# A change to a kernel

A Trainium2 kernel in raw Bass. Each change is traced through the code before it is run; then its result is given, and at the end why.

## The inputs

From the reference program:

~~~python
kernel_name = 'mk_adaln_ffn_d1_seqx_r2_6d4edf'
~~~

The reference program's inputs, by name, type and shape:

~~~text
x: float32 [2, 2048, 512]
cond_64: float32 [2, 64]
mask_BxS_bf1: bool [2, 2048]
L0_cond_g_norm: float32 [512]
L0_cond_Wq: float32 [512, 1024]
L0_cond_Wkv: float32 [512, 128]
L0_cond_q_scale: float32 [64]
L0_cond_k_scale: float32 [64]
L0_cond_null_attn_bias: float32 [16]
L0_cond_w0: float32 [1, 512]
L0_cond_b0: float32 [512]
L0_cond_g0: float32 [512]
L0_cond_w1: float32 [512, 512]
L0_cond_b1: float32 [512]
L0_cond_g1: float32 [512]
L0_cond_w2: float32 [512, 16]
L0_cond_b2: float32 [16]
L0_cond_Wout: float32 [1024, 512]
L0_cond_g_out: float32 [512]
L0_ffn_packed_weight: int32 [65536]
L0_ffn_weight_scale: float32 [1]
L0_ffn_bias: float32 [512]
~~~

## The kernel

This version passes the check below. Parts that the changes do not touch are left out, as marked.

~~~python
from contextlib import ExitStack
import concourse.bass as bass
from concourse import mybir
from concourse.alu_op_type import AluOpType as ALU
F32 = mybir.dt.float32
F16 = mybir.dt.float16
BF16 = mybir.dt.bfloat16
I32 = mybir.dt.int32
U8 = mybir.dt.uint8
ACT = mybir.ActivationFunctionType
AX = mybir.AxisListType
P = 128
B = 2
S = 2048
D = 512
H = 16
DH = 64
KC = D // P
NT = S // P
NB = S // 512
# ... lines 21 to 26 stand in the diff
HEADROOM = 16.0
MASKED = -30000.0
LEAD = 256
TABW = LEAD + S
TW = S + P
# ... lines 32 to 37 stand in the diff
    top += top % 2
    def step(s, known):
        for stage, lag in stages:
            if not known or 0 <= s - lag < n:
                yield stage, lag
    for s in range(top):
        for stage, lag in step(s, True):
            stage(s - lag, (s - lag) % 2)
    with eng.Fori(0, (n - top) // 2) as i:
# ... lines 47 to 52 left out
def build(nc, x, cond, mask, g_norm, Wq, Wkv, q_scale, k_scale, null_bias, w0, b0, g0, w1, b1, g1,
          w2, b2, Wout, g_out, packed, w_scale, f_bias, out):
    table = nc.dram_tensor("bias_table", (H, TABW), F32, kind="Internal").ap()
    with ExitStack() as ctx:
        def sb(name, shape, dt):
            return ctx.enter_context(nc.sbuf_tensor(name, shape, dt))
        def sem(name):
            return ctx.enter_context(nc.semaphore(name))
        ps = ctx.enter_context(nc.psum_tensor("ps", [P, 8, 512], F32))
        ident = sb("ident", [P, P], F32)
        ident16 = sb("ident16", [P, P], F16)
        identb = sb("identb", [P, P], BF16)
        flip = sb("flip", [P, P], F32)
        flip16 = sb("flip16", [P, P], F16)
# ... lines 67 to 75 left out
        dequant = sb("dequant", [P, 1], F32)
        qs_b = sb("qs_b", [P, DH], F32)
        qk_scale = sb("qk_scale", [P, DH], F32)
        null_v = sb("null_v", [P, VW], F32)
        null_kT = sb("null_kT", [P, 2], F16)
        null_shift = sb("null_shift", [P, H], F32)
        mask8 = sb("mask8", [P, B * NT], U8)
        maskf = sb("maskf", [P, B * NT], F32)
        qo = sb("qo", [P, H, S // 2], F32)
# ... lines 85 to 93 stand in the diff
        def carve(region, *shape):
            n = 1
            for s in shape:
                n *= s
            a = region[:, cursor[0]:cursor[0] + n]
            cursor[0] += n
            if len(shape) == 2:
                return a.rearrange("p (a b) -> p a b", a=shape[0])
            if len(shape) == 3:
                return a.rearrange("p (a b c) -> p a b c", a=shape[0], b=shape[1])
            return a
        x_in = carve(work, 2, D)
        xn = carve(work, 2, D)
        xT = carve(work, 2, KC, P)
        q_sb = carve(work, 2, PROJ + 1)
        v_mask = carve(work, 2, VW)
        sq = carve(work, QKW)
        qn = carve(work, 2, QKW)
        qhl = carve(work, 2, H * DH).bitcast(F16).rearrange("p a (h w) -> p a h w", w=P)
# ... lines 113 to 118 stand in the diff
        rstd = sb("rstd", [P, 2, 1], F32)
        ss = sb("ss", [P, 2, H + 1], F32)
# ... lines 121 to 128 stand in the diff
        oT = carve(work, 2, 2 * KC, P)
        zn = carve(work, D)
        y = carve(work, 2, D)
        y1 = carve(work, D)
        y2 = carve(work, D)
        yq = carve(work, 2, D // 2).bitcast(BF16)
        yT = carve(work, 2, D // 2).bitcast(BF16).rearrange("p u (c r) -> p u c r", c=KC)
        x_re = carve(work, 2, D)
        xb = carve(work, 2, D)
        o_fin = carve(work, 2, D)
        assert cursor[0] <= 11328
# ... lines 140 to 145 left out
        cursor[0] = 0
        w1_sb = carve(flat, KC, D)
        w2_sb = carve(flat, KC, H)
        w0_b, b0_b, g0_b, b1_b, g1_b = (carve(flat, D) for _ in range(5))
        hid = carve(flat, 2, 2, D)
        hid_n = carve(flat, 2, D)
        hid_g = carve(flat, 2, 2, D)
        hid_s = carve(flat, 2, 2, D)
        hidT = carve(flat, 2, 2, D).rearrange("p l u (c r) -> p l u c r", c=KC)
        assert cursor[0] <= H * S // 2
        cursor[0] = 11328 - 7 * D
        packed_sb = carve(work, D).bitcast(I32)
        tern_i = carve(work, KC, D).bitcast(I32)
        tern = carve(work, KC, D // 2).bitcast(BF16)
# ... lines 160 to 163 left out
        bias_t = probs[0:H, :, :, :].rearrange("p a b c -> p (a b c)")[:, 0:TABW]
# ... lines 165 to 173 left out
        nk_b = sb("nk_b", [P, DH], F32)
        nk_w = sb("nk_w", [P, DH], F32)
# ... lines 176 to 178 left out
        nk_n = sb("nk_n", [P, DH], F32)
        nk_hl = sb("nk_hl", [P, 4, DH], F16)
        ld_mlp, ld_tern, ld_proj, ld_out, ld_mask = (sem(n) for n in (
            "ld_mlp", "ld_tern", "ld_proj", "ld_out", "ld_mask"))
        consts = sem("consts")
        tern_chain, tern_ready, tern_turned, tern_copied = (sem(n) for n in (
            "tern_chain", "tern_ready", "tern_turned", "tern_copied"))
        setup_chain, null_done, null_rs, null_turned = (sem(n) for n in (
            "setup_chain", "null_done", "null_rs", "null_turned"))
        wg_done = sem("wg_done")
        M = [{n: sem(f"m{l}_{n}") for n in ("h", "st", "mv", "ve", "rstd", "n", "g", "s", "T", "Tc", "mm")}
             for l in range(2)]
        bias_row, bias_chain, bias_done, shift_mm, null_shift_ok, table_stored = (sem(n) for n in (
            "bias_row", "bias_chain", "bias_done", "shift_mm", "null_shift_ok", "table_stored"))
        x_ld, c_xr, c_out = ([sem(f"{n}{u}") for u in range(2)] for n in ("x_ld", "c_xr", "c_out"))
        b_st, b_mv, b_ve, b_rstd, b_xn, b_xT, b_xTc, b_proj, b_qc, b_sq, b_ss, b_ssm, b_rinv = (
            sem(n) for n in ("b_st", "b_mv", "b_ve", "b_rstd", "b_xn", "b_xT", "b_xTc",
                             "b_proj", "b_qc", "b_sq", "b_ss", "b_ssm", "b_rinv"))
# ... lines 197 to 204 stand in the diff
        c_y1, c_y2, c_yq, c_yT, c_yTc, c_f, c_xb, c_fin = (sem(n) for n in (
            "c_y1", "c_y2", "c_yq", "c_yT", "c_yTc", "c_f", "c_xb", "c_fin"))
        CB = 2 * NP
        passed = sem("passed")
        def alone(eng):
            eng.sem_inc(passed, 1)
        block = ctx.enter_context(nc.Block())
        @block.sync
        def _(sp):
            for s in c_out:
                sp.sem_inc(s, 16)
            sp.sem_inc(tab_ld, 16)
# ... lines 217 to 219 left out
            for dst, src in ((w0_b, w0[0, :]), (b0_b, b0), (g0_b, g0), (b1_b, b1), (g1_b, g1),
                             (nb_b[:, :], null_bias), (qs_b[:, :], q_scale), (qk_scale[:, :], k_scale),
                             (nk_b[:, :], cond[0, :]), (ws_b[:, :], w_scale)):
                sp.dma_start(dst, bc(src)).then_inc(ld_mlp, 16)
# ... lines 224 to 227 left out
            sp.dma_start(wqkv[:, :, 0:H * DH], Wq.rearrange("(c p) n -> p c n", p=P)).then_inc(ld_proj, 16)
            sp.dma_start(wqkv[:, :, H * DH:PROJ], Wkv.rearrange("(c p) n -> p c n", p=P)).then_inc(ld_proj, 16)
            sp.dma_start(gn[:, :], g_norm.rearrange("(c p) -> p c", p=P),
                         allow_slow_non_contiguous=True).then_inc(ld_proj, 16)
            sp.dma_start(null_v[:, 0:DH], bc(cond[1, :])).then_inc(ld_proj, 16)
# ... lines 233 to 240 left out
            with sp.Fori(0, B) as b:
                sp.wait_ge(c_fin, NT * b + 2)
                alone(sp)
                def load_x(t, u):
                    sp.wait_ge(b_xn, NT * b + t + 1)
                    alone(sp)
                    sp.dma_start(x_in[:, u, :], x[b, bass.ds(t * P, P), :]).then_inc(x_ld[u], 16)
                skewed(sp, NT, [(load_x, 0)])
                with sp.Fori(0, H // 2) as h2:
                    for u in range(2):
                        h = h2 * 2 + u
                        sp.wait_ge(biased, (b * H + h - 1) * NP + CB)
                        sp.wait_ge(tab_ld, 16 * (b * H + h) + 16)
                        alone(sp)
                        src = bass.AP(table.tensor, h * TABW + 1, [[1, P], [1, TW]])
                        sp.dma_start(tab[:, u * TW:(u + 1) * TW], src).then_inc(tab_ld, 16)
                sp.wait_ge(expd, (b + 1) * H * NP)
                alone(sp)
                def reload_x(t, u):
                    sp.wait_ge(c_xb, NT * b + t + 1)
                    alone(sp)
                    sp.dma_start(x_re[:, u, :], x[b, bass.ds(t * P, P), :]).then_inc(c_xr[u], 16)
                def store(t, u):
                    sp.wait_ge(c_fin, NT * b + t + 1 + 2)
                    alone(sp)
                    sp.dma_start(out[b, bass.ds(t * P, P), :], o_fin[:, u, :]).then_inc(c_out[u], 16)
                skewed(sp, NT, [(reload_x, 0), (store, 3)])
            for u in range(2):
# ... lines 269 to 275 stand in the diff
            pool.affine_select(out=ident[:, :], in_=ident[:, :], compare_op=ALU.not_equal, fill=1.0,
                               base=0, pattern=[[-1, P]], channel_multiplier=1).then_inc(consts, 1)
            pool.memset(flip[:, :], 0.0).then_inc(consts, 1)
            pool.wait_ge(consts, 3)
            pool.affine_select(out=flip[:, :], in_=flip[:, :], compare_op=ALU.not_equal, fill=1.0,
                               base=1 - P, pattern=[[1, P]], channel_multiplier=1).then_inc(consts, 1)
            pool.wait_ge(consts, 4)
            pool.tensor_copy(flip16[:, :], flip[:, :]).then_inc(consts, 1)
# ... lines 284 to 290 left out
            pool.memset(null_v[:, DH:VW], 1.0).then_inc(consts, 1)
# ... lines 292 to 294 left out
            def m_power(layer):
                def f(t, u):
                    s = M[layer]
# ... lines 298 to 302 left out
            def m_gain(layer):
                def f(t, u):
                    s = M[layer]
                    pool.wait_ge(s["n"], t + 1 + 2)
                    pool.wait_ge(s["s"], t + 1)
                    pool.tensor_tensor(hid_g[:, layer, u, :], hid_n[:, layer, :], (g0_b, g1_b)[layer],
                                       ALU.mult).then_inc(s["g"], 1)
# ... lines 310 to 312 left out
            with pool.Fori(0, B) as b:
# ... lines 314 to 321 left out
                def b_low(t, u):
                    pool.wait_ge(b_hi, 2 * (NT * b + t + 1))
                    pool.tensor_tensor(qhl[:, u, :, DH:P],
                                       qn[:, u, 0:H * DH].rearrange("p (h d) -> p h d", d=DH),
                                       qhl[:, u, :, 0:DH], ALU.subtract).then_inc(b_lo, 1)
                    pool.tensor_tensor(khl[:, u, 2:4, :],
                                       kn[:, u, :].unsqueeze(1).to_broadcast([P, 2, DH]),
                                       khl[:, u, 0:2, :], ALU.subtract).then_inc(b_lo, 1)
                skewed(pool, NT, [(b_power, 0), (b_length, 4), (b_low, 4)])
                def null_part(h, i):
                    n = (b * H + h) * NB + i
                    pool.wait_ge(o_added, n + 1)
                    pool.tensor_tensor(
# ... lines 335 to 357 stand in the diff
                    alone(pool)
                    pool.tensor_copy(o_stage[:, u, :].rearrange("p (h d) -> p h d", d=DH),
                                     o_all[:, :, bass.ds(t, 1), :].squeeze(2)).then_inc(c_stage, 1)
                def c_power(t, u):
                    pool.wait_ge(c_ve, NT * b + t + 1)
                    pool.tensor_tensor(rstd[:, u, :], ve[:, u, :], minus_half[:, 0:1],
                                       ALU.pow).then_inc(c_rstd, 1)
                def c_gain(t, u):
                    pool.wait_ge(c_zn, NT * b + t + 1 + 2)
                    pool.wait_ge(c_y1, NT * b + t + 1)
                    pool.tensor_tensor(y[:, u, :], zn, gout_b[:, :], ALU.mult).then_inc(c_y, 1)
                def c_resid(t, u):
                    pool.wait_ge(c_xr[u], 8 * (NT * b + t - u) + 16)
                    pool.wait_ge(c_fin, NT * b + t + 1)
                    pool.tensor_tensor(xb[:, u, :], x_re[:, u, :], fbias_b[:, :], ALU.add).then_inc(c_xb, 1)
                skewed(pool, NT, [(c_power, 3), (stage_o, 0), (c_gain, 3), (c_resid, 6)])
        @block.scalar
        def _(act):
            act.wait_ge(consts, 12)
            def m_silu(layer):
                def f(t, u):
                    s = M[layer]
# ... lines 380 to 383 left out
            def m_copy(layer):
                def f(t, u):
                    s = M[layer]
                    act.wait_ge(s["T"], t + 1 + 2)
                    act.wait_ge(s["mm"], t + 1)
                    act.copy(hidT[:, layer, u, :, :], ps[:, layer, :].rearrange("p (c r) -> p c r", c=KC)
                             ).then_inc(s["Tc"], 1)
                return f
            act.sem_inc(M[0]["s"], 2)
            act.sem_inc(M[1]["s"], 2)
            act.sem_inc(M[0]["Tc"], 1)
            act.sem_inc(M[1]["Tc"], 1)
            act.sem_inc(b_qc, 3)
# ... lines 397 to 402 stand in the diff
            with act.Fori(0, B) as b:
                def b_xt(t, u):
                    g = NT * b + t
                    act.wait_ge(b_xT, g + 1 + 2)
                    act.wait_ge(b_proj, 3 * g + 3)
                    act.copy(xT[:, u, :, :], ps[:, 0, :].rearrange("p (c r) -> p c r", c=KC)
                             ).then_inc(b_xTc, 1)
                def b_q(t, u):
# ... lines 411 to 413 left out
                    for n, w in enumerate((512, 512, PROJ - 1024)):
                        act.wait_ge(b_proj, 3 * g + n + 1 + 6)
                        act.copy(q_sb[:, u, 512 * n:512 * n + w], ps[:, 1 + n, 0:w]).then_inc(b_qc, 1)
# ... lines 417 to 419 left out
                def b_high(t, u):
                    g = NT * b + t
                    act.wait_ge(b_qn, g + 1 + 2)
                    act.wait_ge(b_turned, g + 1)
                    act.copy(qhl[:, u, :, 0:DH],
                             qn[:, u, 0:H * DH].rearrange("p (h d) -> p h d", d=DH)).then_inc(b_hi, 1)
                    act.wait_ge(b_kn, g + 1)
                    act.copy(khl[:, u, 0:2, :], kn[:, u, :].unsqueeze(1).to_broadcast([P, 2, DH])
                             ).then_inc(b_hi, 1)
# ... lines 429 to 434 stand in the diff
                    g = NT * b + t
                    act.wait_ge(b_snd, g + 1 + 1)
                    act.activation(p_null[:, bass.ds(t, 1), :].squeeze(1), sn[:, u, :], ACT.Exp
                                   ).then_inc(b_pn, 1)
                skewed(act, NT, [(b_xt, 2), (b_turn, 5), (b_null, 8), (b_high, 4), (b_q, 3)])
                def exps(h, k):
# ... lines 441 to 451 stand in the diff
                        act.wait_ge(c_T, g + 1 + 2)
                        act.wait_ge(c_z, g + 1)
                        act.copy(oT[:, u, 4 * n:4 * n + 4, :],
                                 ps[:, n, :].rearrange("p (c r) -> p c r", c=KC)).then_inc(c_Tc, 1)
                def c_yturn(t, u):
                    g = NT * b + t
                    act.wait_ge(c_yT, g + 1 + 2)
                    act.wait_ge(c_f, g + 1)
                    act.copy(yT[:, u, :, :], ps[:, 4, 0:256].bitcast(BF16).rearrange("p (c r) -> p c r", c=KC)
# ... lines 461 to 463 left out
        def _(dve):
            for s, n in ((M[0]["n"], 2), (M[1]["n"], 2), (b_xn, 2), (b_v, 2), (b_qn, 2), (b_ss, 1),
                         (b_cd, 1), (b_snd, 1), (biased, CB), (o_added, 2), (c_y1, 2), (c_fin, 2),
                         (c_zn, 2), (c_yq, 1), (M[1]["h"], 2), (bias_row, 2)):
                dve.sem_inc(s, n)
# ... lines 469 to 473 left out
            dve.tensor_scalar(tern, tern_i, 1.0, None, ALU.subtract).then_inc(tern_ready, 1)
            dve.wait_ge(ld_mlp, 16 * 14)
            dve.tensor_tensor(qk_scale[:, :], qk_scale[:, :], qs_b[:, :], ALU.mult).then_inc(setup_chain, 1)
            dve.tensor_tensor(nk_w[:, :], nk_b[:, :], nk_b[:, :], ALU.mult).then_inc(setup_chain, 1)
# ... lines 478 to 480 left out
            dve.tensor_reduce(nk_ss[:, :], nk_w[:, :], AX.X, ALU.add).then_inc(setup_chain, 1)
            dve.wait_ge(setup_chain, 4)
            dve.tensor_scalar(nk_sm[:, :], nk_ss[:, :], 1e-24, UNIT ** -2, ALU.max, ALU.mult
# ... lines 484 to 486 left out
            dve.scalar_tensor_tensor(out=nk_n[:, :], in0=nk_b[:, :], scalar=nk_r[:, 0:1],
                                     in1=qk_scale[:, :], op0=ALU.mult, op1=ALU.mult).then_inc(setup_chain, 1)
            dve.wait_ge(setup_chain, 5)
            two = nk_n[:, :].unsqueeze(1).to_broadcast([P, 2, DH])
            dve.tensor_copy(nk_hl[:, 0:2, :], two).then_inc(setup_chain, 1)
            dve.wait_ge(setup_chain, 6)
            dve.tensor_tensor(nk_hl[:, 2:4, :], two, nk_hl[:, 0:2, :], ALU.subtract).then_inc(setup_chain, 1)
            dve.wait_ge(null_turned, 1)
            dve.tensor_copy(null_kT[:, :], ps[:, 6, :].bitcast(F16).rearrange("p (a r) -> p a r", r=P)
                            [:, 0:2, 0:1].squeeze(2)).then_inc(setup_chain, 1)
            dve.wait_ge(tern_turned, 1)
            for k in range(2):
                dve.tensor_copy(ternT[:, 2 * k:2 * k + 2, :],
                                ps[:, 4 + k, :].bitcast(BF16).rearrange("p (c n) -> p c n", c=2)
                                ).then_inc(tern_copied, 1)
            def m_hidden(layer):
                def f(t, u):
                    s = M[layer]
                    if layer == 0:
                        dve.scalar_tensor_tensor(out=hid[:, 0, u, :], in0=w0_b,
                                                 scalar=pos[:, bass.ds(t, 1)], in1=b0_b,
                                                 op0=ALU.mult, op1=ALU.add).then_inc(s["h"], 1)
                        dve.wait_ge(s["h"], t + 1)
                    else:
                        dve.wait_ge(M[0]["mm"], t + 1 + 2)
                        dve.tensor_tensor(hid[:, 1, u, :], ps[:, 2 + u, :], b1_b, ALU.add).then_inc(s["h"], 1)
# ... lines 513 to 515 left out
                    alone(dve)
                    dve.bn_aggr(m_mv[:, layer, u, :], m_stats[:, layer, :]).then_inc(s["mv"], 1)
                    dve.wait_ge(s["mv"], t + 1)
                    dve.tensor_scalar(m_ve[:, layer, u, :], m_mv[:, layer, u, 1:2], EPS, None, ALU.add
                                      ).then_inc(s["ve"], 1)
                return f
            def m_norm(layer):
                def f(t, u):
                    s = M[layer]
                    dve.wait_ge(s["rstd"], t + 1)
                    dve.wait_ge(s["g"], t + 1)
                    dve.tensor_scalar(hid_n[:, layer, :], hid[:, layer, u, :], m_mv[:, layer, u, 0:1],
                                      m_rstd[:, layer, u, :], ALU.subtract, ALU.mult).then_inc(s["n"], 1)
                return f
            def m_bias(t, u):
                dve.wait_ge(M[1]["mm"], t + 1 + 2)
                dve.tensor_scalar(bias_t[:, bass.ds(t * P + LEAD, P)], ps[0:H, 4 + u, 0:P], b2_c[:, 0:1], None,
                                  ALU.add).then_inc(bias_row, 1)
# ... lines 534 to 539 left out
            dve.scalar_tensor_tensor(out=bmax[:, :], in0=qk_abs[0:H, :], scalar=8.0, in1=bmax2[:, :],
                                     op0=ALU.mult, op1=ALU.add).then_inc(bias_chain, 1)
            dve.wait_ge(bias_chain, 3)
            dve.tensor_scalar(shift[:, :], bmax[:, :], -1.0, HEADROOM, ALU.mult, ALU.add).then_inc(bias_chain, 1)
            dve.wait_ge(bias_chain, 4)
            dve.tensor_scalar(diag[:, :], ident[0:H, 0:H], shift[:, 0:1], None, ALU.mult).then_inc(bias_chain, 1)
            dve.tensor_scalar(bias_t[:, LEAD:TABW], bias_t[:, LEAD:TABW], shift[:, 0:1], None, ALU.add
                              ).then_inc(bias_done, 1)
            dve.wait_ge(shift_mm, 1)
            dve.tensor_tensor(null_shift[:, :], ps[:, 7, 0:H], nb_b[:, :], ALU.add).then_inc(null_shift_ok, 1)
            dve.wait_ge(ld_proj, 16 * 4)
            for c in range(KC):
                dve.tensor_scalar(wqkv[:, c, :], wqkv[:, c, :], gn[:, c:c + 1], None, ALU.mult
# ... lines 553 to 557 left out
            dve.tensor_scalar(dequant[:, :], ws_b[:, :], 1.0 / 127.0, None, ALU.mult).then_inc(setup_chain, 1)
            with dve.Fori(0, B) as b:
                dve.memset(q_sb[:, :, PROJ:PROJ + 1], 1.0).then_inc(ones_set, 1)
                dve.wait_ge(ones_set, b + 1)
                def b_stat(t, u):
# ... lines 563 to 566 left out
                    alone(dve)
                    dve.bn_aggr(mv[:, u, :], stats[:, u, :]).then_inc(b_mv, 1)
                    dve.wait_ge(b_mv, g + 1)
                    dve.tensor_scalar(ve[:, u, :], mv[:, u, 1:2], EPS, None, ALU.add).then_inc(b_ve, 1)
                def b_norm(t, u):
# ... lines 572 to 574 left out
                    dve.tensor_scalar(xn[:, u, :], x_in[:, u, :], mv[:, u, 0:1], rstd[:, u, :],
                                      ALU.subtract, ALU.mult).then_inc(b_xn, 1)
                def b_sum(t, u):
                    g = NT * b + t
                    dve.wait_ge(b_sq, g + 1)
                    dve.tensor_reduce(ss[:, u, :], sq.rearrange("p (h d) -> p h d", d=DH), AX.X, ALU.add
                                      ).then_inc(b_ss, 1)
                    dve.wait_ge(b_ss, g + 1 + 1)
                    dve.tensor_scalar(ssm[:, u, :], ss[:, u, :], 1e-24, UNIT ** -2, ALU.max, ALU.mult
                                      ).then_inc(b_ssm, 1)
                def b_unit(t, u):
                    g = NT * b + t
                    dve.wait_ge(b_qc, 3 * g + 3 + 3)
                    dve.wait_ge(b_turned, g + 1)
                    dve.tensor_scalar(v_mask[:, u, :], q_sb[:, u, QKW:PROJ + 1],
                                      maskf[:, bass.ds(g, 1)], None, ALU.mult).then_inc(b_v, 1)
                    dve.wait_ge(b_rinv, g + 1)
                    dve.wait_ge(b_lo, 2 * g + 2)
                    dve.tensor_tensor(qn[:, u, :].rearrange("p (h d) -> p h d", d=DH),
                                      q_sb[:, u, 0:QKW].rearrange("p (h d) -> p h d", d=DH),
                                      rinv[:, u, :].unsqueeze(2).to_broadcast([P, H + 1, DH]), ALU.mult
                                      ).then_inc(b_qn, 1)
                    dve.wait_ge(b_qn, g + 1 + 2)
                    dve.tensor_tensor(kn[:, u, :], qn[:, u, H * DH:QKW], qk_scale[:, :], ALU.mult
                                      ).then_inc(b_kn, 1)
                def b_turn(t, u):
                    g = NT * b + t
                    dve.wait_ge(b_turned, g + 1 + 2)
                    dve.tensor_copy(qT[:, 8:16, bass.ds(t * P, P)],
                                    ps[:, 5, :].bitcast(F16).rearrange("p (h r) -> p h r", r=P)
                                    ).then_inc(b_cd, 1)
# ... lines 606 to 613 stand in the diff
                    dve.wait_ge(b_sn, g + 1)
                    dve.scalar_tensor_tensor(out=sn[:, u, :], in0=ps[:, 7, 0:H], scalar=SCORE,
                                             in1=null_shift[:, :], op0=ALU.mult, op1=ALU.add
                                             ).then_inc(b_snd, 1)
                skewed(dve, NT, [(b_sum, 4), (b_norm, 1), (b_stat, 0), (b_turn, 5), (b_null, 8), (b_unit, 4)])
                def bias(h, k):
                    n = (b * H + h) * NP + k
                    i, q = PAIRS[k]
                    c0 = 256 if k in LASTS else 0
                    if k == 0:
# ... lines 624 to 653 stand in the diff
                drain(H - 1, NB - 1)
                def c_stat(t, u):
                    g = NT * b + t
                    dve.wait_ge(c_z, g + 1 + 2)
                    dve.bn_stats(stats[:, u, :], ps[:, 2 + u, :]).then_inc(c_st, 1)
                    dve.wait_ge(c_st, g + 1)
                    alone(dve)
                    dve.bn_aggr(mv[:, u, :], stats[:, u, :]).then_inc(c_mv, 1)
                    dve.wait_ge(c_mv, g + 1)
                    dve.tensor_scalar(ve[:, u, :], mv[:, u, 1:2], EPS, None, ALU.add).then_inc(c_ve, 1)
                def c_norm(t, u):
                    g = NT * b + t
                    dve.wait_ge(c_rstd, g + 1)
                    dve.wait_ge(c_y, g + 1)
                    dve.tensor_scalar(zn, ps[:, 2 + u, :], mv[:, u, 0:1], rstd[:, u, :],
                                      ALU.subtract, ALU.mult).then_inc(c_zn, 1)
                def c_quant(t, u):
                    g = NT * b + t
                    dve.wait_ge(c_y, g + 1 + 1)
# ... lines 673 to 677 left out
                    dve.reciprocal(arec[:, :], amx[:, u, :]).then_inc(c_rec, 1)
                    dve.tensor_scalar(rowscale[:, bass.ds(t, 1)], amx[:, u, :], dequant[:, 0:1], None, ALU.mult
                                      ).then_inc(c_rs, 1)
                    dve.wait_ge(c_rec, g + 1)
                    dve.tensor_scalar(ascale[:, :], arec[:, :], 127.0, None, ALU.mult).then_inc(c_as, 1)
                    dve.wait_ge(c_as, g + 1)
                    dve.tensor_scalar(y1, y[:, u, :], ascale[:, 0:1], 127.0, ALU.mult, ALU.min
                                      ).then_inc(c_y1, 1)
                    dve.wait_ge(c_y1, g + 1 + 2)
                    dve.tensor_scalar(y2, y1, -128.0, ROUND, ALU.max, ALU.add).then_inc(c_y2, 1)
                    dve.wait_ge(c_y2, g + 1)
                    dve.wait_ge(c_yT, g + 1)
                    dve.tensor_scalar(yq[:, u, :], y2, ROUND, None, ALU.subtract).then_inc(c_yq, 1)
                def c_final(t, u):
                    g = NT * b + t
                    dve.wait_ge(c_f, g + 1 + 2)
                    dve.wait_ge(c_xb, g + 1 + 2)
                    dve.wait_ge(c_rs, g + 1)
                    dve.wait_ge(c_out[u], 8 * (g - u) + 16)
                    dve.scalar_tensor_tensor(out=o_fin[:, u, :], in0=ps[:, 5 + u, :],
                                             scalar=rowscale[:, bass.ds(t, 1)], in1=xb[:, u, :],
                                             op0=ALU.mult, op1=ALU.add).then_inc(c_fin, 1)
                skewed(dve, NT, [(c_stat, 3), (c_final, 7), (c_quant, 4), (c_norm, 3)])
# ... lines 701 to 707 stand in the diff
            for c in range(KC):
                for s in range(KC):
                    dst = ps[:, 4 + c // 2, :].bitcast(BF16)[:, (c % 2) * D + s * P:(c % 2) * D + (s + 1) * P]
                    last = pe.transpose(dst, tern[:, s, c * P:(c + 1) * P], identb[:, :])
            last.then_inc(tern_turned, 1)
            pe.wait_ge(setup_chain, 7)
            for a in range(2):
                last = pe.transpose(ps[:, 6, :].bitcast(F16)[:, a * P:(a + 1) * P],
                                    nk_hl[:, 2 * a:2 * a + 2, :].rearrange("p a d -> p (a d)"), ident16[:, :])
            last.then_inc(null_turned, 1)
            def m_turn(layer):
                def f(t, u):
                    s = M[layer]
                    pe.wait_ge(s["s"], t + 1 + 2)
                    pe.wait_ge(s["Tc"], t + 1)
                    for c in range(KC):
                        last = pe.transpose(ps[:, layer, c * P:(c + 1) * P],
                                            hid_s[:, layer, u, c * P:(c + 1) * P], ident[:, :])
                    last.then_inc(s["T"], 1)
                return f
            def m_first(t, u):
                pe.wait_ge(M[0]["Tc"], t + 1 + 1)
                pe.wait_ge(M[1]["h"], t + 1)
                for c in range(KC):
                    last = pe.matmul(ps[:, 2 + u, :], hidT[:, 0, u, c, :], w1_sb[:, c, :], start=c == 0,
                                     stop=c == KC - 1)
                last.then_inc(M[0]["mm"], 1)
            def m_second(t, u):
                pe.wait_ge(M[1]["Tc"], t + 1 + 1)
                pe.wait_ge(bias_row, t + 1)
                for c in range(KC):
                    last = pe.matmul(ps[0:H, 4 + u, 0:P], w2_sb[:, c, :], hidT[:, 1, u, c, :], start=c == 0,
                                     stop=c == KC - 1)
                last.then_inc(M[1]["mm"], 1)
# ... lines 742 to 744 left out
            pe.matmul(ps[:, 7, 0:H], ones_h[:, :], diag[:, :], start=True, stop=True).then_inc(shift_mm, 1)
# ... lines 746 to 748 left out
            with pe.Fori(0, B) as b:
                def b_turn_x(t, u):
# ... lines 751 to 753 left out
                    for c in range(KC):
                        last = pe.transpose(ps[:, 0, c * P:(c + 1) * P], xn[:, u, c * P:(c + 1) * P],
                                            ident[:, :])
                    last.then_inc(b_xT, 1)
                def b_project(t, u):
                    g = NT * b + t
                    pe.wait_ge(b_xTc, g + 1 + 1)
                    for n, w in enumerate((512, 512, PROJ - 1024)):
                        pe.wait_ge(b_qc, 3 * g + n + 1)
                        for c in range(KC):
                            last = pe.matmul(ps[:, 1 + n, 0:w], xT[:, u, c, :],
                                             wqkv[:, c, 512 * n:512 * n + w], start=c == 0, stop=c == KC - 1)
                        last.then_inc(b_proj, 1)
                def b_turn_q(t, u):
                    g = NT * b + t
# ... lines 769 to 775 stand in the diff
                    for a in range(2):
                        pe.matmul(ps[:, 6, a * P:(a + 1) * P],
                                  khl[:, u, 2 * a:2 * a + 2, :].rearrange("p a d -> p (a d)"),
                                  flip16[:, :], start=True, stop=True)
                    pe.matmul(ps[:, 6, 2 * P:2 * P + VW], flip[:, :], v_mask[:, u, :], start=True, stop=True
                              ).then_inc(b_turned, 1)
# ... lines 782 to 788 stand in the diff
                            last = pe.matmul(ps[:, 7, h:h + 1], qT[:, h, bass.ds(t * P, P)],
# ... lines 790 to 796 stand in the diff
                    i, q = PAIRS[k]
                    c0 = 256 if k in LASTS else 0
                    pe.wait_ge(biased, n - 1 + CB)
                    for e in range(2):
                        for a in range(2):
                            j = 2 * q + 1 - e
                            last = pe.matmul(ps[:, 2 * (k % 2) + e, c0:512], kT[:, a, j * P:(j + 1) * P],
                                             qT[:, bass.ds(h, 1), 512 * i + c0:512 * i + 512].squeeze(1),
                                             start=a == 0, stop=a == 1)
                    last.then_inc(scored, 1)
                def weigh(h, k):
                    n = (b * H + h) * NP + k
                    i, q = PAIRS[k]
# ... lines 810 to 824 stand in the diff
                        if k >= LAG:
                            weigh(h, k - LAG)
                        elif not first:
                            weigh(h - 1, k - LAG + NP)
                head(0, True)
                with pe.Fori(1, H) as h:
                    head(h, False)
                for k in range(NP - LAG, NP):
                    weigh(H - 1, k)
                def c_turn(t, u):
# ... lines 835 to 837 left out
                    for c in range(2 * KC):
                        last = pe.transpose(ps[:, c // 4, (c % 4) * P:(c % 4 + 1) * P],
                                            o_stage[:, u, c * P:(c + 1) * P], ident[:, :])
                    last.then_inc(c_T, 1)
                def c_project(t, u):
# ... lines 843 to 845 left out
                    for c in range(2 * KC):
                        last = pe.matmul(ps[:, 2 + u, :], oT[:, u, c, :], wout[:, c, :], start=c == 0,
                                         stop=c == 2 * KC - 1)
                    last.then_inc(c_z, 1)
                def c_turn_y(t, u):
# ... lines 851 to 853 left out
                    for c in range(KC):
                        last = pe.transpose(ps[:, 4, 0:256].bitcast(BF16)[:, c * P:(c + 1) * P],
                                            yq[:, u, c * P:(c + 1) * P], identb[:, :])
                    last.then_inc(c_yT, 1)
                def c_ternary(t, u):
# ... lines 859 to 861 left out
                    for c in range(KC):
                        last = pe.matmul(ps[:, 5 + u, :], yT[:, u, c, :], ternT[:, c, :], start=c == 0,
                                         stop=c == KC - 1)
                    last.then_inc(c_f, 1)
# ... lines 866 to 886 left out
~~~

## The check

Each version is built for the chip and then run in the instruction-level simulator with its race detector on. The run must end, and the outputs must be finite and agree with the reference within bounds. A version can fail by a data race, a semaphore race, a deadlock, NaN or inf, wrong values, a read of memory that it has not written, or a refusal by the build. The simulator fills memory that was never written with NaN and refuses most reads of bytes that still belong to an earlier tile.

## Change 1, to the kernel above

~~~diff
--- before.py
+++ after.py
@@ -21,6 +21,7 @@
 QKW = H * DH + DH
 PROJ = QKW + DH
 VW = DH + 1
+VS = 2 * DH + 1
 EPS = 1e-5
 UNIT = 64.0
 SCORE = 8.0 / UNIT ** 2
@@ -32,6 +33,10 @@
 ROUND = 1.5 * 2.0 ** 23
 PAIRS = [(i, q) for i in range(NB) for q in range(2 * i + 2)]
 NP = len(PAIRS)
+RING = 5
+LAG = 3
+DVE_LOW = (3, 7, 11, 15, 18)
+POOL_LOW = tuple(k for k in range(NP) if k not in DVE_LOW)
 LASTS = {PAIRS.index((i, 2 * i + 1)): i for i in range(NB)}
 def skewed(eng, n, stages):
     top = max(lag for _, lag in stages)
@@ -85,9 +90,9 @@
         qT = qo[:, :, :].bitcast(F16)
         o_all = qo[:, :, :].rearrange("p h (t d) -> p h t d", d=DH)
         kT = sb("kT", [P, 2, S], F16)
-        vals = sb("vals", [P, NT, VW], F32)
+        vals = sb("vals", [P, NT, VS], F16)
         p_null = sb("p_null", [P, NT, H], F32)
-        probs = sb("probs", [P, 4, 2, 512], F32)
+        probs = sb("probs", [P, RING, 2, 512], F32)
         tab = sb("tab", [P, 2 * TW], F32)
         work = sb("work", [P, 11328], F32)
         cursor = [0]
@@ -113,6 +118,12 @@
         kn = carve(work, 2, DH)
         khl = carve(work, 2, 2 * DH).bitcast(F16).rearrange("p a (f w) -> p a f w", w=DH)
         assert cursor[0] <= 11328
+        cursor[0] = 0
+        low = carve(work, RING, 512).bitcast(BF16).rearrange("p r (e c) -> p r e c", e=2)
+        high = probs[:, :, :, :].bitcast(BF16).rearrange("p r e (c two) -> p r e c two", two=2)[:, :, :, :, 1]
+        null_tmp = carve(work, 2, 4 * VW)
+        o_part = carve(work, 4, DH)
+        o_sum = carve(work, 2, 4 * DH).rearrange("p u (s d) -> p u s d", s=4)
         stats = sb("stats", [P, 2, 6], F32)
         mv = sb("mv", [P, 2, 2], F32)
         ve = sb("ve", [P, 2, 1], F32)
@@ -121,8 +132,7 @@
         ssm = sb("ssm", [P, 2, H + 1], F32)
         rinv = sb("rinv", [P, 2, H + 1], F32)
         sn = sb("sn", [P, 2, H], F32)
-        null_tmp = sb("null_tmp", [P, 2, 4 * VW], F32)
-        o_sum = sb("o_sum", [P, 2, 4 * VW], F32)
+        denom = sb("denom", [P, 4], F32)
         rec = sb("rec", [P, 2, 4], F32)
         cursor[0] = 0
         o_stage = carve(work, 2, H * DH)
@@ -197,8 +207,10 @@
         ones_set = sem("ones_set")
         b_qn, b_kn, b_v, b_hi, b_lo, b_turned, b_ca, b_cd, b_sn, b_snd, b_pn = (sem(n) for n in (
             "b_qn", "b_kn", "b_v", "b_hi", "b_lo", "b_turned", "b_ca", "b_cd", "b_sn", "b_snd", "b_pn"))
-        tab_ld, scored, biased, expd, pv_done, null_ready, o_added, o_rec, o_stored = (sem(n) for n in (
-            "tab_ld", "scored", "biased", "expd", "pv_done", "null_ready", "o_added", "o_rec", "o_stored"))
+        tab_ld, scored, biased, expd, pv_done, null_ready, o_low, o_added, o_den, o_rec, o_stored = (
+            sem(n) for n in ("tab_ld", "scored", "biased", "expd", "pv_done", "null_ready", "o_low",
+                             "o_added", "o_den", "o_rec", "o_stored"))
+        low_dve, low_pool, b_vh = (sem(n) for n in ("low_dve", "low_pool", "b_vh"))
         c_stage, c_T, c_Tc, c_z, c_st, c_mv, c_ve, c_rstd, c_zn, c_y, c_am, c_amx, c_rec, c_as, c_rs = (
             sem(n) for n in ("c_stage", "c_T", "c_Tc", "c_z", "c_st", "c_mv", "c_ve", "c_rstd", "c_zn",
                              "c_y", "c_am", "c_amx", "c_rec", "c_as", "c_rs"))
@@ -269,7 +281,7 @@
                 sp.wait_ge(c_out[u], 16 * (B * NT // 2) + 16)
         @block.gpsimd
         def _(pool):
-            for s, n in ((M[0]["g"], 1), (M[1]["g"], 1), (b_lo, 4), (o_stored, 2), (c_y, 1), (c_xb, 2)):
+            for s, n in ((M[0]["g"], 1), (M[1]["g"], 1), (b_lo, 4), (c_y, 1), (c_xb, 2)):
                 pool.sem_inc(s, n)
             pool.memset(ident[:, :], 0.0).then_inc(consts, 1)
             pool.wait_ge(consts, 1)
@@ -335,23 +347,22 @@
                         null_tmp[:, i % 2, :].rearrange("p (s d) -> p s d", d=VW),
                         p_null[:, 4 * i:4 * i + 4, bass.ds(h, 1)].to_broadcast([P, 4, VW]),
                         null_v[:, :].unsqueeze(1).to_broadcast([P, 4, VW]), ALU.mult).then_inc(null_ready, 1)
-                def store_o(h, i):
-                    n = (b * H + h) * NB + i
-                    pool.wait_ge(o_rec, n + 1)
-                    pool.tensor_tensor(
-                        o_all[:, bass.ds(h, 1), 4 * i:4 * i + 4, :].squeeze(1),
-                        o_sum[:, i % 2, :].rearrange("p (s d) -> p s d", d=VW)[:, :, 0:DH],
-                        rec[:, i % 2, :].unsqueeze(2).to_broadcast([P, 4, DH]), ALU.mult).then_inc(o_stored, 1)
+                def low_part(h, k):
+                    n = (b * H + h) * NP + k
+                    c0 = 256 if k in LASTS else 0
+                    r = k % RING
+                    pool.wait_ge(expd, n + 1)
+                    pool.wait_ge(pv_done, n + 1)
+                    pool.tensor_tensor(low[:, r, :, c0:512], probs[:, r, :, c0:512], high[:, r, :, c0:512],
+                                       ALU.subtract).then_inc(low_pool, 1)
                 pool.wait_ge(b_pn, NT * (b + 1) + 2)
-                for i in range(NB):
-                    null_part(0, i)
-                    if i:
-                        store_o(0, i - 1)
-                with pool.Fori(1, H) as h:
-                    for i in range(NB):
-                        null_part(h, i)
-                        store_o(h if i else h - 1, (i - 1) % NB)
-                store_o(H - 1, NB - 1)
+                with pool.Fori(0, H) as h:
+                    for k in range(NP):
+                        i, q = PAIRS[k]
+                        if q == 0:
+                            null_part(h, i)
+                        if k in POOL_LOW:
+                            low_part(h, k)
                 pool.wait_ge(o_stored, (b + 1) * H * NB + 2)
                 def stage_o(t, u):
                     pool.wait_ge(c_T, NT * b + t + 1)
@@ -397,6 +408,7 @@
             act.sem_inc(b_xTc, 1)
             act.sem_inc(b_ca, 1)
             act.sem_inc(b_pn, 2)
+            act.sem_inc(o_stored, 2)
             act.sem_inc(c_Tc, 1)
             act.sem_inc(c_yTc, 1)
             skewed(act, NT, [(m_copy(0), 3), (m_copy(1), 8), (m_silu(0), 2), (m_silu(1), 7)])
@@ -429,6 +441,8 @@
                 def b_turn(t, u):
                     g = NT * b + t
                     act.wait_ge(b_turned, g + 1 + 2)
+                    act.copy(vals[:, bass.ds(t, 1), 0:DH].squeeze(1), ps[:, 6, 2 * P:2 * P + DH]
+                             ).then_inc(b_vh, 1)
                     act.copy(qT[:, 0:8, bass.ds(t * P, P)],
                              ps[:, 4, :].bitcast(F16).rearrange("p (h r) -> p h r", r=P)).then_inc(b_ca, 1)
                 def b_null(t, u):
@@ -441,11 +455,27 @@
                     n = (b * H + h) * NP + k
                     c0 = 256 if k in LASTS else 0
                     act.wait_ge(biased, n + 1 + CB)
-                    act.activation(probs[:, k % 4, :, c0:512], probs[:, k % 4, :, c0:512], ACT.Exp
+                    act.activation(probs[:, k % RING, :, c0:512], probs[:, k % RING, :, c0:512], ACT.Exp
                                    ).then_inc(expd, 1)
-                with act.Fori(0, H) as h:
+                def store_o(h, i):
+                    n = (b * H + h) * NB + i
+                    act.wait_ge(o_rec, n + 1)
+                    act.wait_ge(o_added, n + 1 + 2)
+                    for s in range(4):
+                        last = act.activation(o_all[:, bass.ds(h, 1), 4 * i + s, :].squeeze(1),
+                                              o_sum[:, i % 2, s, :], ACT.Copy, scale=rec[:, i % 2, s:s + 1])
+                    last.then_inc(o_stored, 1)
+                def head(h, first):
                     for k in range(NP):
                         exps(h, k)
+                        if k >= LAG + 2 and k - LAG - 2 in LASTS:
+                            store_o(h, LASTS[k - LAG - 2])
+                        if k < LAG + 2 and not first and k - LAG - 2 + NP in LASTS:
+                            store_o(h - 1, LASTS[k - LAG - 2 + NP])
+                head(0, True)
+                with act.Fori(1, H) as h:
+                    head(h, False)
+                store_o(H - 1, NB - 1)
                 def c_turn(t, u):
                     g = NT * b + t
                     for n in range(2):
@@ -606,8 +636,11 @@
                     dve.tensor_copy(kT[:, :, bass.ds(t * P, P)],
                                     ps[:, 6, 0:2 * P].rearrange("p (a r) -> p a r", r=P)
                                     ).then_inc(b_cd, 1)
-                    dve.tensor_copy(vals[:, bass.ds(t, 1), :].squeeze(1), ps[:, 6, 2 * P:2 * P + VW]
-                                    ).then_inc(b_cd, 1)
+                    dve.tensor_copy(vals[:, bass.ds(t, 1), 2 * DH:VS].squeeze(1),
+                                    ps[:, 6, 2 * P + DH:2 * P + VW]).then_inc(b_cd, 1)
+                    dve.wait_ge(b_vh, g + 1)
+                    dve.tensor_tensor(vals[:, bass.ds(t, 1), DH:2 * DH].squeeze(1), ps[:, 6, 2 * P:2 * P + DH],
+                                      vals[:, bass.ds(t, 1), 0:DH].squeeze(1), ALU.subtract).then_inc(b_cd, 1)
                 def b_null(t, u):
                     g = NT * b + t
                     dve.wait_ge(b_pn, g + 1)
@@ -624,30 +657,48 @@
                         dve.wait_ge(tab_ld, 16 * (b * H + h + 1) + 16)
                     dve.wait_ge(scored, n + 1)
                     dve.wait_ge(pv_done, n + 1)
-                    dst = probs[:, k % 4, :, c0:512]
+                    dst = probs[:, k % RING, :, c0:512]
                     t_ap = tab[:, bass.ds((h % 2) * TW + (512 * i - 256 * q + c0), 2 * P)]
                     t_ap = bass.AP(t_ap.tensor, t_ap.offset, [t_ap.ap[0], [P, 2], [1, 512 - c0]])
                     dve.scalar_tensor_tensor(out=dst, in0=ps[:, 2 * (k % 2):2 * (k % 2) + 2, c0:512],
                                              scalar=SCORE, in1=t_ap, op0=ALU.mult, op1=ALU.add
                                              ).then_inc(biased, 1)
+                def low_part(h, k):
+                    n = (b * H + h) * NP + k
+                    c0 = 256 if k in LASTS else 0
+                    r = k % RING
+                    dve.wait_ge(expd, n + 1)
+                    dve.tensor_tensor(low[:, r, :, c0:512], probs[:, r, :, c0:512], high[:, r, :, c0:512],
+                                      ALU.subtract).then_inc(low_dve, 1)
                 def drain(h, i):
                     n = (b * H + h) * NB + i
                     last = PAIRS.index((i, 2 * i + 1))
-                    dve.wait_ge(pv_done, (b * H + h) * NP + last + 1 + 4)
+                    z = 4 + 2 * (i % 2)
+                    dve.wait_ge(pv_done, (b * H + h) * NP + last + 1 + RING)
                     dve.wait_ge(null_ready, n + 1)
                     dve.wait_ge(o_stored, n + 1)
-                    dve.tensor_tensor(o_sum[:, i % 2, :], ps[:, 4 + i % 2, 0:4 * VW], null_tmp[:, i % 2, :],
-                                      ALU.add).then_inc(o_added, 1)
-                    dve.wait_ge(o_added, n + 1 + 2)
-                    dve.reciprocal(rec[:, i % 2, :], o_sum[:, i % 2, :].rearrange("p (s d) -> p s d", d=VW)
-                                   [:, :, DH:VW].squeeze(2)).then_inc(o_rec, 1)
+                    acc = ps[:, z:z + 2, 0:2 * VS].rearrange("p z (s d) -> p z s d", d=VS)
+                    null = null_tmp[:, i % 2, :].rearrange("p (z s d) -> p z s d", z=2, d=VW)
+                    part = o_part[:, :, :].rearrange("p (z s) d -> p z s d", z=2)
+                    total = o_sum[:, i % 2, :, :].rearrange("p (z s) d -> p z s d", z=2)
+                    dve.tensor_tensor(denom[:, :].rearrange("p (z s) -> p z s", z=2), acc[:, :, :, 2 * DH],
+                                      null[:, :, :, DH], ALU.add).then_inc(o_den, 1)
+                    dve.tensor_tensor(part, acc[:, :, :, DH:2 * DH], null[:, :, :, 0:DH], ALU.add
+                                      ).then_inc(o_low, 1)
+                    dve.wait_ge(o_den, n + 1)
+                    dve.reciprocal(rec[:, i % 2, :], denom[:, :]).then_inc(o_rec, 1)
+                    dve.wait_ge(o_low, n + 1)
+                    dve.tensor_tensor(total, acc[:, :, :, 0:DH], part, ALU.add).then_inc(o_added, 1)
                 def head(h, first):
                     for k in range(NP):
                         bias(h, k)
-                        if k >= 3 and k - 3 in LASTS:
-                            drain(h, LASTS[k - 3])
-                        if k < 3 and not first and k - 3 + NP in LASTS:
-                            drain(h - 1, LASTS[k - 3 + NP])
+                        if k >= 1 and k - 1 in DVE_LOW:
+                            low_part(h, k - 1)
+                        if k >= LAG + 1 and k - LAG - 1 in LASTS:
+                            drain(h, LASTS[k - LAG - 1])
+                        if k < LAG + 1 and not first and k - LAG - 1 + NP in LASTS:
+                            drain(h - 1, LASTS[k - LAG - 1 + NP])
+                assert NP - 1 not in DVE_LOW
                 head(0, True)
                 with dve.Fori(1, H) as h:
                     head(h, False)
@@ -701,7 +752,7 @@
         @block.tensor
         def _(pe):
             for s, n in ((M[0]["T"], 2), (M[1]["T"], 2), (M[0]["mm"], 2), (M[1]["mm"], 2), (b_xT, 2),
-                         (b_proj, 6), (b_turned, 2), (pv_done, 4), (c_T, 2), (c_z, 2), (c_yT, 2), (c_f, 2)):
+                         (b_proj, 6), (b_turned, 2), (pv_done, RING), (c_T, 2), (c_z, 2), (c_yT, 2), (c_f, 2)):
                 pe.sem_inc(s, n)
             pe.wait_ge(consts, 12)
             pe.wait_ge(tern_ready, 1)
@@ -769,7 +820,7 @@
                     pe.wait_ge(b_lo, 2 * g + 2 + 4)
                     pe.wait_ge(b_v, g + 1 + 2)
                     pe.wait_ge(b_ca, g + 1)
-                    pe.wait_ge(b_cd, 3 * g + 1)
+                    pe.wait_ge(b_cd, 4 * g + 1)
                     for h in range(H):
                         pe.transpose(ps[:, 4 + h // 8, :].bitcast(F16)[:, (h % 8) * P:(h % 8 + 1) * P],
                                      qhl[:, u, h, :], ident16[:, :])
@@ -782,7 +833,7 @@
                 def b_null_score(t, u):
                     g = NT * b + t
                     pe.wait_ge(b_ca, g + 1 + 1)
-                    pe.wait_ge(b_cd, 3 * g + 3 + 1)
+                    pe.wait_ge(b_cd, 4 * g + 2 + 1)
                     pe.wait_ge(b_snd, g + 1)
                     for h in range(H):
                         for a in range(2):
@@ -790,7 +841,7 @@
                                              null_kT[:, a:a + 1], start=a == 0, stop=a == 1)
                     last.then_inc(b_sn, 1)
                 skewed(pe, NT, [(b_turn_x, 2), (b_turn_q, 5), (b_project, 3), (b_null_score, 7)])
-                pe.wait_ge(b_cd, 3 * NT * (b + 1) + 1)
+                pe.wait_ge(b_cd, 4 * NT * (b + 1) + 1)
                 pe.wait_ge(b_pn, NT * (b + 1) + 2)
                 def score(h, k):
                     n = (b * H + h) * NP + k
@@ -810,15 +861,20 @@
                     if q == 0:
                         pe.wait_ge(o_added, (b * H + h) * NB + i + 1)
                     pe.wait_ge(expd, n + 1)
-                    for e in (1, 0):
-                        j = 2 * q + 1 - e
-                        for s in range(max(0, j - 4 * i), 4):
-                            last = pe.matmul(ps[:, 4 + i % 2, s * VW:(s + 1) * VW],
-                                             probs[:, k % 4, e, s * P:(s + 1) * P], vals[:, j, :],
-                                             start=(j == 0 and s == 0), stop=(j == 4 * i + s),
-                                             skip_group_check=True)
+                    for part, parts in enumerate((high, low)):
+                        if part and k in DVE_LOW:
+                            pe.wait_ge(low_dve, (b * H + h) * len(DVE_LOW) + DVE_LOW.index(k) + 1)
+                        elif part:
+                            pe.wait_ge(low_pool, (b * H + h) * len(POOL_LOW) + POOL_LOW.index(k) + 1)
+                        for e in (1, 0):
+                            j = 2 * q + 1 - e
+                            for s in range(max(0, j - 4 * i), 4):
+                                last = pe.matmul(
+                                    ps[:, 4 + 2 * (i % 2) + s // 2, (s % 2) * VS:(s % 2 + 1) * VS],
+                                    parts[:, k % RING, e, s * P:(s + 1) * P], vals[:, j, :],
+                                    start=(part == 0 and j == 0 and s % 2 == 0),
+                                    stop=(part == 1 and j == 4 * i + s), skip_group_check=True)
                     last.then_inc(pv_done, 1)
-                LAG = 2
                 def head(h, first):
                     for k in range(NP):
                         score(h, k)
~~~

### Trace

1. Hunks in order.
 - Constants: VS=129, RING=5, LAG=3, DVE_LOW and POOL_LOW at module level.
 - `vals` becomes F16 [P,16,129]; `probs` gets 5 slots.
 - `low`, `null_tmp`, `o_part`, `o_sum` are carved from `work` at cursor 0; `high` is a bf16 view of `probs`; `denom` is new.
 - New semaphores: o_low, o_den, low_dve, low_pool, b_vh.
 - Pool: `store_o` goes, `low_part` comes, and the o_stored preset goes.
 - Act: o_stored preset 2, a `vals` copy in `b_turn`, `store_o` in `head`.
 - DVE: new vals writes, `low_part`, a four-instruction `drain`, new lags.
 - PE: pv_done preset 5, b_cd counts of 4 per tile, two-part `weigh` over banks 4 to 7.

2. Space per partition: vals 4160 to 4128 B, probs 16384 to 20480, two buffers of 2080 removed, denom 16 added. Net −80 B, so space cannot be the refusal.

3. Does `work` have another user during attention? `low` is elements 0..2560, null_tmp to 3080, o_part to 3336, o_sum to 3848. They lie over x_in, xn, xT and the start of q_sb. Pool starts after `pool.wait_ge(b_pn, NT * (b + 1) + 2)`; the last b_pn follows b_snd, b_sn and all projections and transposes. DVE's first write there follows expd, which follows PE's same b_pn wait. Afterwards, o_stage (0..2048) waits for all o_stored, and oT (2048..4096) comes after that. x_re starts at 7680, so its early reload after expd touches none of these. The next x load waits on c_fin. The aliasing is ordered.

4. Views. `low` is RING×512 fp32 = RING×1024 bf16, split as e=2, c=512. `high` takes element 1 of each pair, the upper half of each fp32 word, with step 2. So high is the truncated probability and low the bf16 remainder. Both operands of the new matmul are 2-byte (bf16 against f16). The Trainium skill does not say a mix of these is forbidden; fp32 is on neither side.

5. vals. Act writes 0:64 from ps bank 6, increments b_vh; DVE writes column 128, waits `b_vh, g + 1`, then writes 64:128. b_cd increments per tile: qT, kT, ones, remainder = 4, preset 1. PE's `4 * g + 1` therefore means g full tiles; `4 * g + 2 + 1` means qT and kT of tile g; at the end 4·16·(b+1)+1 means all of them. Act's read of bank 6 is covered transitively by b_vh before PE refills the bank.

6. Bank 6 question: Act's `ps[:, 6, 2 * P:2 * P + DH]` and DVE's kT copy of `ps[:, 6, 0:2 * P]` are both released by b_turned, with nothing between them. The PSUM page of the Trainium skill says two different engines on one bank and quadrant collide on the chip, reads against reads included. Act takes bank 6 first with 64 elements, while DVE first copies 1024 elements of bank 5, but Act may arrive late, so this separation is timing only. Both are reads, so the bytes themselves do not conflict. This stays open as a risk: a detector that counts two reads would report it.

7. Ring. NP=20 and 20%5=0, so slots continue across heads. Preset 5 and `pv_done ≥ n+1` mean weigh n−5 is done. For n=5 that is weigh 0. DVE `low_part` has no pv_done wait of its own, but `bias(h,k)` on the same queue waited for the same value. Pool has its own wait. Weigh increments after both parts, hence after low's reads of `probs`; bias may then overwrite the slot.

8. Low counts. DVE_LOW has 5 entries, POOL_LOW 15; the waits use h·5+index+1 and h·15+index+1. DVE handles k at step k+1 ≤ 19, inside the same head. Each semaphore has one incrementing engine.

9. Deadlock. LASTS = 1, 5, 11, 19. PE weighs k at step k+3; DVE drains L at step L+4; Act stores at L+5. Bias(k) needs weigh(k−5), issued at PE step k−2. Weigh 3 needs low_dve of 3, issued at DVE step 4, which needs score 4 and weigh −1, both before PE step 6. The tightest place is the head edge: Pool's null_part(h,1) at k=2 needs drain(h−1,3), at DVE step 3, which needs weigh 19 of the previous head (PE step 2) and its low, which Pool issued before. Bias 3 needs score 3, which needs only bias 1. No cycle. Weigh of i=1 (k=2, PE step 5) needs that same drain at DVE step 3. The last store comes after the final drain.

10. Drain slots. o_stored preset 2 and `o_stored, n + 1` mean store n−2 is done before rec and o_sum of that parity are rewritten. null_part's o_added wait means drain n−2 is done, and o_added is incremented only after waits on o_den and o_low, so earlier reads of null_tmp and of PSUM are finished. denom and o_part are single, yet writer and reader are both DVE: the reciprocal and total read them several instructions before the next drain's write, and the skill's VectorE page has the next op start after the pipe empties. The read-after-writes have semaphores.

11. PSUM groups. Bank 4+2(i%2)+s//2, columns (s%2)·129, at most 258 of 512. At j=0, s=0 clears the first bank, s=1 overwrites on clear bits; s=2 clears the second, s=3 overwrites. e=1 is issued first, so j=0 is first for every i. The low part accumulates. Drain reads one pair while PE writes the other; reuse waits on o_added. Banks 6 and 7 from phase B are drained before the b_cd and b_pn waits finish.

12. Masked pairs: for k in LASTS, j is 4i+2 or 4i+3, so s≥2 and only columns 256..512 are read, exactly those written in low and probs.

13. store_o. It writes o_all(h,4i+s) over qT's block i of head h, after drain i and hence after all scores for i. The increment sits on the fourth activation; ScalarE is strict FIFO. The pointer scale is a [P,1] fp32 operand. `acc` has three free dimensions, with one PSUM input per instruction. All legal.

14. Values: acc[0:64]+acc[64:128]+null over acc[128]+null; high plus low keeps about 16 bits. Close to reference.

15. Forecast: counts, slots, aliases and groups all close. The riskiest new access is Act's bank 6 read beside DVE's kT read; its data side is closed by `dve.wait_ge(b_vh, g + 1)`, while the two reads themselves stay unordered. A pass is the likelier result, with a bank conflict as the main alternative.

Verdict before the run: it passes the check (chance of passing: 69 in 100).

### Result

The version failed with a data race.

~~~text
PsumBankConflict: PSUM bank conflict (core 0): Activation READ(ps) and the earlier DVE READ(ps) both use PSUM bank 6, partitions 0-31, and nothing orders them: the earlier instruction is DVE instruction #239 and engine Activation is only synchronized with DVE instructions through #230.
Prior Instruction I-2600 : DVE TensorCopy out=[dt.float16@vals_set+128:[[2064, 128], [1, 1]]] in=[dt.float32@ps_set+3392:[[4096, 128], [1, 1]]]  update:S[b_cd]++1
Current Instruction I-1175 : ACT TensorCopy wait:S[b_turned]>=R[Activation_tmp_1091] out=[dt.float16@vals_set:[[2064, 128], [1, 64]]] in=[dt.float32@ps_set+3328:[[4096, 128], [1, 64]]]  update:S[b_vh]++1
~~~

## Trying a fix

Step 6 names this fault: the Activation READ is the `b_vh` copy at ps+3328, and DVE instruction #239 is the ones-column copy at ps+3392. `b_vh` is waited for only after it. The wait must precede both early DVE reads of bank 6, the `kT` copy included.

~~~diff
--- before.py
+++ after.py
@@ -634,4 +634,5 @@
                                     ps[:, 5, :].bitcast(F16).rearrange("p (h r) -> p h r", r=P)
                                     ).then_inc(b_cd, 1)
+                    dve.wait_ge(b_vh, g + 1)
                     dve.tensor_copy(kT[:, :, bass.ds(t * P, P)],
                                     ps[:, 6, 0:2 * P].rearrange("p (a r) -> p a r", r=P)
@@ -639,5 +640,4 @@
                     dve.tensor_copy(vals[:, bass.ds(t, 1), 2 * DH:VS].squeeze(1),
                                     ps[:, 6, 2 * P + DH:2 * P + VW]).then_inc(b_cd, 1)
-                    dve.wait_ge(b_vh, g + 1)
                     dve.tensor_tensor(vals[:, bass.ds(t, 1), DH:2 * DH].squeeze(1), ps[:, 6, 2 * P:2 * P + DH],
                                       vals[:, bass.ds(t, 1), 0:DH].squeeze(1), ALU.subtract).then_inc(b_cd, 1)
~~~

All DVE reads of bank 6 in a tile now follow Act's read. Act's next read follows `b_turned`, which PE raises only after `b_cd` reaches `4 * g + 1`, so the previous tile's DVE reads are finished. Act's copy needs only `b_turned`, so moving the wait adds no cycle, and no count or space changes. The remaining risk is a second fault in the attention ring or drain that this early stop hid. Chance of passing: 82 in 100.

The patched version failed with a data race.

~~~text
RaceCondition: Single-core race (core 0)
WRITE(denom) without proper synchronization with prior op READ(denom) which is DVE instruction #474, but this WRITE is only synchronized with DVE instructions through #473.
Prior Instruction I-3329 : DVE Reciprocal wait:S[o_den]>=R[DVE_tmp_3322] out=[dt.float32@rec_set+4:[[8, 128], [1, 4]]] in=[dt.float32@denom_set:[[4, 128], [1, 4]]]  update:S[o_rec]++1
Current Instruction I-3353 : DVE TensorTensor wait:S[o_stored]>=R[DVE_tmp_3349] out=[dt.float32@denom_set:[[4, 128], [1, 4]]] in=[dt.float32@ps_set+2176:[[4096, 128], [512, 2], [129, 2]], dt.float32@work_set+2624:[[11328, 128], [65, 4]]] op=AluOpType.add  update:S[o_den]++1
~~~

### A second try, on top of the first

The bank 6 fault is gone; the run now shows one it hid. I-3329 is DVE #474, the reciprocal reading `denom` for an odd `i` (rec+4); I-3353 is the `denom` write for an even `i` (work+2624). They fit `drain(h - 1, 3)` at k=3 and `drain(h, 0)` at k=5. Act's `store_o(h - 1, 3)` waits for `o_rec` at k=4, after its `exps(h, 4)`, while DVE's `low_part` at k=4 needs only `exps(h, 3)`. DVE is therefore synchronized only through #473, the `part` write, by `o_low`. The change made `denom` single and step 10 relied on queue order. `o_part` has the same slip: the total reads it, the next drain rewrites it. Before drain n, `o_rec` must reach n and `o_added`, preset 2, n + 2.

~~~diff
--- before.py
+++ after.py
@@ -682,4 +682,6 @@
                     part = o_part[:, :, :].rearrange("p (z s) d -> p z s d", z=2)
                     total = o_sum[:, i % 2, :, :].rearrange("p (z s) d -> p z s d", z=2)
+                    dve.wait_ge(o_rec, n)
+                    dve.wait_ge(o_added, n + 2)
                     dve.tensor_tensor(denom[:, :].rearrange("p (z s) -> p z s", z=2), acc[:, :, :, 2 * DH],
                                       null[:, :, :, DH], ALU.add).then_inc(o_den, 1)
~~~

Both waits ask for work that DVE issued in the previous drain, so they add no cycle. At n = 0 they need 0 and the preset 2, which hold. The first covers the reciprocal's read of `denom`, the second the total's read of `o_part`. Slots of `rec`, `o_sum` and `null_tmp` already have cross-engine waits. What remains is an unseen fault in later batches or in the last phase, or a numerical bound. Chance of passing: 84 in 100.

The patched version passed the check.

The pass confirms the two patches together; the second was not tried without the first, and the patched version was not run on a chip. Both faults are cured by real waits. Given up is the overlap of DVE's `kT` and ones copies with Act's `vals` copy. The second patch's waits were added together, so neither is shown necessary: "`o_rec` must reach n" is unproven, since `o_added` follows the reciprocal on DVE's queue.

## Why change 1 failed

The rule that decides the first fault goes by bank and quadrant, reads against reads and disjoint columns included. It comes from the message and from the Trainium skill's PSUM page. In the kernel before the change the printed readers of bank 6 after `b_turned` were all on DVE; Act's `b_turn` read bank 4. A chip would be exposed too: the page reports `PSUM_COLLISION` and wrong data for ScalarE-read with VectorE-read when they overlap. Whether they overlap in a given run depends on timing.

The second fault has its own rule: the check asks for a wait or an explicit drain between a read and a later write of the same bytes even when both are on DVE's queue. Before the change the reciprocal read `o_sum[:, i % 2, :]`, whose slot was rewritten two drains later behind `o_stored, n + 1`. That wait covers the store two drains back, which suits two slots and not the single `denom` and `o_part`.

The trace in hindsight. Step 6 found the place, cited the right rule and said that "this separation is timing only". It then softened the matter to "a detector that counts two reads would report it", and step 15 forecast a pass although it called the reads "unordered". The check lists a data race as a failure and the result files this PSUM bank conflict under it, so an unordered pair was enough.

Step 6 also paired Act's read only with the kT copy. The reported partner is the ones copy, the last bank 6 read before DVE's `b_vh` wait; the kT copy had the same lack of order.

Step 10 saw that `denom` and `o_part` are single and relied on DVE's own order between the reads and the next drain's writes. It accepted the pipeline drain as enough, and the second run refused exactly that for `denom`. The VectorE page of the Trainium skill calls that drain a start-to-start gap, not a visibility fence; its measured warning is about a read after a write, so it does not show that a chip would fail here. The step needed to ask which wait reaches the previous drain, most of all at the head edge, where two drains stand two values of k apart.

The counts in steps 2, 5 and 7 hold.

To carry over. When a change moves one PSUM read to another engine, list every access to that bank and quadrant on the other engines and require that semaphores order each pair, directly or through a third engine, reads and disjoint columns included. A wait placed after some of those accesses does not cover them. When a change replaces two slots by one, a wait that reaches two uses back no longer protects the reuse; find one that reaches the last use, on the same engine too.
